# A change to a kernel

A Trainium2 kernel in Tile for eight cores. Each change is traced through the code before it is run; then its result is given, and at the end why.

## The inputs

From the reference program:

~~~python
kernel_name = 'mk_flamingo_gated_d2_seqx_r8_683344'
~~~

The reference program's inputs, by name, type and shape, before any split over the cores:

~~~text
x: bfloat16 [8, 128, 256]
ctx_1024: bfloat16 [8, 128, 128]
fside_BxSx2_0: bfloat16 [8, 128, 2]
g_xattn: bfloat16 [2]
g_ffn: bfloat16 [2]
L0_xattn_Wq: bfloat16 [256, 2048]
L0_xattn_Wk: bfloat16 [128, 2048]
L0_xattn_Wv: bfloat16 [128, 2048]
L0_xattn_Wo: bfloat16 [2048, 256]
L0_xattn_gq: bfloat16 [128]
L0_xattn_gk: bfloat16 [128]
L0_ffn_W_up: bfloat16 [1024, 256]
L0_ffn_W_gate: bfloat16 [1024, 256]
L0_ffn_W_down: bfloat16 [256, 1024]
L1_xattn_Wq: bfloat16 [256, 256]
L1_xattn_Wkv: bfloat16 [128, 512]
L1_xattn_Wout: bfloat16 [256, 256]
L1_xattn_bout: bfloat16 [256]
L1_ffn_gate_w: bfloat16 [8, 256]
L1_ffn_w_gate: bfloat16 [8, 256, 176]
L1_ffn_w_up: bfloat16 [8, 256, 176]
L1_ffn_w_down: bfloat16 [8, 176, 256]
~~~

## The kernel

This version passes the check below.

~~~python
import math
from contextlib import ExitStack
import numpy as np
from concourse import mybir
F32 = mybir.dt.float32
BF = mybir.dt.bfloat16
H16 = mybir.dt.float16
A = mybir.AluOpType
ACT = mybir.ActivationFunctionType
AX = mybir.AxisListType
_ALL = ("core_a", "core_b", "hbm")
GROUPS = [list(range(8))]
def input_shard_spec():
    return {
        "x": (_ALL, None, None),
        "ctx_1024": (_ALL, None, None),
        "fside_BxSx2_0": (_ALL, None, None),
        "L0_ffn_W_up": (_ALL, None),
        "L0_ffn_W_gate": (_ALL, None),
        "L0_ffn_W_down": (None, _ALL),
    }
def _tables():
    p = np.arange(128)
    ident = np.eye(128, dtype=np.float32)
    one = np.ones((128, 16), np.float32)
    mask = np.zeros((128, 32), np.float32)
    for h in range(32):
        i, j = h // 12, h % 12
        mask[8 * j : 8 * j + 8, h] = 1.0
        mask[96 + j if i < 2 else (64 + j if j < 4 else 92 + j), h] = 1.0
    esel = np.zeros((128, 1408), np.float32)
    for e in range(8):
        esel[e, e * 176 : (e + 1) * 176] = 1.0
    t16 = np.concatenate([ident, one, mask], 1).astype(np.float16)
    return t16, esel.astype(np.float16)
HOP = {"PE": 0.06, "ACT": 0.15, "DVE": 0.13, "POOL": 0.1, "NET": 0.0}
CROSS = 0.19
SLACK = 0.0
EPS = 0.3
class Plan:
    POOLS = {"b": 6, "c": 1}
    def __init__(self):
        self.ops = []
    def __call__(self, eng, dur, f, *deps, ready=0.0, new=None, use=()):
        users = set(use) | ({new} if new else set())
        self.ops.append([eng, dur, f, [d for d in deps if d is not None], ready, new, users])
        return len(self.ops) - 1
    def lag(self, a, b):
        return HOP[self.ops[b][0]] if self.ops[a][0] == self.ops[b][0] else CROSS
    def run(self):
        ops, n = self.ops, len(self.ops)
        after = [[] for _ in ops]
        for i, o in enumerate(ops):
            for d in o[3]:
                after[d].append(i)
        rank = [0.0] * n
        for i in range(n - 1, -1, -1):
            rank[i] = ops[i][1] + (SLACK if ops[i][0] == "NET" else 0.0) + max([self.lag(i, j) + rank[j] for j in after[i]], default=0.0)
        users = {}
        for i, o in enumerate(ops):
            for k in o[6]:
                users.setdefault(k, []).append(i)
        end, free, left = {}, {}, set(range(n))
        taken = {k: [] for k in self.POOLS}
        def start(i):
            eng, _, _, deps, ready, new, _ = ops[i]
            if any(d not in end for d in deps):
                return None
            t = max([ready, free.get(eng, 0.0)] + [end[d] + self.lag(d, i) for d in deps])
            if new:
                pool = "c" if new[:2] == "c:" else "b"
                if len(taken[pool]) >= self.POOLS[pool]:
                    old = users[taken[pool][-self.POOLS[pool]]]
                    if any(u not in end for u in old):
                        return None
                    t = max([t] + [end[u] + CROSS for u in old])
            return t
        while left:
            cand = {}
            for i in left:
                t = start(i)
                if t is not None:
                    cand.setdefault(ops[i][0], []).append((-rank[i], i, t))
            best = None
            for c in cand.values():
                pick, limit = None, 1e9
                for _, i, t in sorted(c):
                    if t + ops[i][1] <= limit + EPS:
                        if pick is None or t < pick[0] - 1e-9:
                            pick = (t, i)
                        limit = min(limit, t)
                if best is None or pick[0] < best[0]:
                    best = pick
            t, i = best
            left.discard(i)
            end[i] = t + ops[i][1]
            if ops[i][0] != "NET":
                free[ops[i][0]] = end[i]
            if ops[i][5]:
                taken["c" if ops[i][5][:2] == "c:" else "b"].append(ops[i][5])
            if ops[i][2] is not None:
                ops[i][2]()
def kernel(tc, ins, outs):
    nc = tc.nc
    out = outs[0]
    t16_np, te_np = _tables()
    d16 = nc.inline_tensor(t16_np, name="tab_half")
    de = nc.inline_tensor(te_np, name="tab_experts")
    V, S, G, PE = nc.vector, nc.scalar, nc.gpsimd, nc.tensor
    with (
        tc.sbuf_pool(name="sb", bufs=1) as sb,
        tc.sbuf_pool(name="wk", bufs=4) as wk,
        tc.psum_pool(name="pb", bufs=6) as pb,
        tc.psum_pool(name="pt", bufs=1) as pt,
        tc.psum_pool(name="py", bufs=1) as py,
        tc.manual_schedule(),
        ExitStack() as stack,
    ):
        def P(shape=(128, 512), dt=F32):
            return pb.tile(list(shape), dt, name="bank", tag="bank")
        shelf = pt.tile([128, 512], F32, name="shelf")
        cols = shelf[:, 0:64]
        def SM(w, dt=F32):
            v = shelf[:, 64:192]
            return v[:, :w] if dt == F32 else v.bitcast(dt)[:, :w]
        def J(ap):
            return ap.rearrange("p (j t) -> p j t", t=128)
        def sbt(shape, dt, name):
            return sb.tile(shape, dt, name=name)
        xb = sbt([128, 256], BF, "xb")
        ctx = sbt([128, 128], BF, "ctx")
        t16 = sbt([128, 176], H16, "t16")
        esel = sbt([128, 1408], H16, "esel")
        pos = sbt([128, 2], BF, "pos")
        gqk = sbt([128, 2], F32, "gqk")
        gates = sbt([128, 4], F32, "gates")
        wsh = sbt([128, 3, 256], BF, "wsh")
        wq = [sbt([128, 2, 512], BF, f"wq{c}") for c in range(4)]
        wk_ = [sbt([128, 512], BF, f"wk{c}") for c in range(4)]
        wv = [sbt([128, 512], BF, f"wv{c}") for c in range(4)]
        wo = [sbt([128, 4, 256], BF, f"wo{c}") for c in range(4)]
        def load_k(eng, c):
            eng.dma_start(out=wk_[c][:], in_=ins["L0_xattn_Wk"][:, c * 512 : (c + 1) * 512])
        def load_q(eng, c):
            eng.dma_start(out=wq[c][:], in_=ins["L0_xattn_Wq"][:, c * 512 : (c + 1) * 512].rearrange("(a p) n -> p a n", p=128))
        def load_v(eng, c):
            eng.dma_start(out=wv[c][:], in_=ins["L0_xattn_Wv"][:, c * 512 : (c + 1) * 512])
        nc.sync.dma_start(out=xb[:], in_=ins["x"][0])
        nc.scalar.dma_start(out=pos[:], in_=ins["fside_BxSx2_0"][0])
        G.dma_start(out=ctx[:], in_=ins["ctx_1024"][0])
        nc.sync.dma_start(out=t16[:], in_=d16[:, :])
        load_q(nc.scalar, 0)
        load_k(nc.sync, 0)
        G.dma_start(out=gates[:, 0:2], in_=ins["g_xattn"].rearrange("(o n) -> o n", o=1).to_broadcast([128, 2]))
        G.dma_start(out=gates[:, 2:4], in_=ins["g_ffn"].rearrange("(o n) -> o n", o=1).to_broadcast([128, 2]))
        nc.sync.dma_start(out=wsh[:, 0, :], in_=ins["L0_ffn_W_up"][:, :])
        nc.sync.dma_start(out=wsh[:, 1, :], in_=ins["L0_ffn_W_gate"][:, :])
        nc.sync.dma_start(
            out=wsh[:, 2, :].rearrange("p (a e) -> p a e", a=2),
            in_=ins["L0_ffn_W_down"].rearrange("(a p) e -> p a e", p=128),
        )
        load_v(nc.sync, 0)
        w1kv = sbt([128, 512], BF, "w1kv")
        nc.sync.dma_start(out=w1kv[:], in_=ins["L1_xattn_Wkv"][:, :])
        for c in range(1, 4):
            load_k(nc.sync, c)
            load_q(nc.sync, c)
            load_v(nc.sync, c)
        for c in range(4):
            nc.sync.dma_start(out=wo[c][:], in_=ins["L0_xattn_Wo"][c * 512 : (c + 1) * 512, :].rearrange("(a p) n -> p a n", p=128))
        w1q = sbt([128, 2, 256], BF, "w1q")
        w1o = sbt([128, 2, 256], BF, "w1o")
        bo = sbt([128, 256], BF, "bo")
        gw = sbt([128, 256], BF, "gw")
        mg = sbt([128, 2, 1408], BF, "mg")
        mu = sbt([128, 2, 1408], BF, "mu")
        md = sbt([128, 11, 256], BF, "md")
        nc.sync.dma_start(out=w1q[:], in_=ins["L1_xattn_Wq"].rearrange("(a p) n -> p a n", p=128))
        nc.sync.dma_start(out=w1o[:], in_=ins["L1_xattn_Wout"].rearrange("(a p) n -> p a n", p=128))
        nc.sync.dma_start(out=bo[:], in_=ins["L1_xattn_bout"].rearrange("(o n) -> o n", o=1).to_broadcast([128, 256]))
        V.memset(gw[:], 0.0)
        nc.sync.dma_start(out=gw[0:8, :], in_=ins["L1_ffn_gate_w"][:, :])
        nc.sync.dma_start(out=esel[:], in_=de[:, :])
        def load_experts():
            for a in range(2):
                for t, k in ((mg, "L1_ffn_w_gate"), (mu, "L1_ffn_w_up")):
                    nc.sync.dma_start(
                        out=t[:, a, :].rearrange("p (e f) -> p e f", e=8),
                        in_=ins[k][:, a * 128 : (a + 1) * 128, :].rearrange("e p f -> p e f"),
                    )
            nc.sync.dma_start(out=md[:], in_=ins["L1_ffn_w_down"].rearrange("e f d -> (e f) d").rearrange("(a p) d -> p a d", p=128))
        KR = (4.0, 6.6, 8.2, 9.8)
        QR = (4.3, 7.4, 9.0, 10.6)
        VR = (5.8, 7.8, 9.4, 11.0)
        OR = (11.8, 12.6, 13.4, 14.2)
        ident = t16[:, 0:128]
        ones = t16[:, 128:129]
        mask = t16[:, 144:176]
        def spread(col):
            return col.to_broadcast([128, 128])
        cst = sbt([128, 2], F32, "cst")
        onesf = sbt([128, 128], F32, "onesf")
        v1 = sbt([128, 32, 9], H16, "v1")
        wte = sbt([128, 128], H16, "wte")
        warm = sbt([128, 512], H16, "warm")
        freq = sbt([128, 2, 2, 2, 2], F32, "freq")
        phase = sbt([128, 16], F32, "phase")
        V.memset(warm[:], 0.0)
        V.memset(cst[:, 0:1], 1e-5)
        V.memset(cst[:, 1:2], -0.5)
        V.memset(phase[:, 0:8], 0.25)
        V.memset(phase[:, 8:16], 0.0)
        for i, f in enumerate((1.0, 0.01)):
            f = f / (2 * math.pi)
            V.memset(freq[:, 0, :, i, :], f)
            for w in range(2):
                V.memset(freq[:, 1, :, i, w : w + 1], f if w else -f)
        V.memset(onesf[:], 1.0)
        V.memset(v1[:], 1.0)
        V.memset(wte[:], 0.0)
        eps, mhalf = cst[:, 0:1], cst[:, 1:2]
        table = S.preload_act_table_set
        part = sbt([128, 3], F32, "part")
        allp = sbt([128, 8, 3], F32, "allp")
        tern = sbt([128, 768], BF, "tern")
        allw = sbt([128, 8, 768], BF, "allw")
        fin = sbt([128, 256], BF, "fin")
        every = sbt([128, 8, 256], BF, "every")
        cc = stack.enter_context(tc.collective(replica_groups=GROUPS, shared_outs=[allp[:], allw[:], every[:]], sems=6))
        def send(k, dst, src):
            inc = cc.remote_dma_broadcast_einops(dst, src, remote_sem=cc.sems[k], repeat="R p f -> S p R f")
            cc.wait_inc(cc.sems[k], inc, acquire=[dst])
        def heat(n):
            w = P()
            for _ in range(n):
                PE.matmul(w[:], lhsT=warm[:, 0:128], rhs=warm[:], start=True, stop=True)
        op = Plan()
        def hot(n, dep, name):
            op("PE", 0.263 * n, lambda: heat(n), dep, new=name)
        D = {}
        def layernorm(tag, xin, dep, pow_=False):
            st, ag, ve = sbt([128, 6], F32, f"st{tag}"), sbt([128, 2], F32, f"ag{tag}"), sbt([128, 2], F32, f"ve{tag}")
            xh, xT = sbt([128, 256], H16, f"xh{tag}"), sbt([128, 2, 128], H16, f"xT{tag}")
            r = ve[:, 1:2]
            h = op("DVE", 0.335, lambda: V.bn_stats(out=st[:], in_=xin), dep, ready=2.3)
            h = op("DVE", 0.075, lambda: V.bn_aggr(out=ag[:], in_=st[:]), h)
            if pow_:
                h = op("DVE", 0.07, lambda: V.tensor_scalar(out=ve[:, 0:1], in0=ag[:, 1:2], scalar1=1e-5, scalar2=None, op0=A.add), h)
                h = op("POOL", 0.5, lambda: G.tensor_tensor(out=r, in0=ve[:, 0:1], in1=mhalf, op=A.pow), h)
            else:
                h = op("ACT", 0.15, lambda: S.activation(ve[:, 0:1], ag[:, 1:2], ACT.Ln, bias=eps), h)
                h = op("ACT", 0.1, lambda: S.activation(r, ve[:, 0:1], ACT.Exp, scale=-0.5), h)
            rs = h
            h = op("DVE", 0.3, lambda: V.tensor_scalar(out=xh[:], in0=xin, scalar1=ag[:, 0:1], scalar2=r, op0=A.subtract, op1=A.mult), h)
            return to_cols(xh, xT, h), xT, rs, (ag[:, 0:1], r)
        def to_cols(src, dst, dep):
            d = {}
            key = f"c:T{dep}"
            def tr():
                d["t"] = SM(256, H16)
                for a in range(2):
                    PE.transpose(d["t"][:, a * 128 : (a + 1) * 128], src[:, a * 128 : (a + 1) * 128], ident)
            h = op("PE", 0.13, tr, dep, new=key)
            return op("DVE", 0.2, lambda: V.tensor_copy(dst[:], J(d["t"])), h, use=[key])
        table("silu_and_others")
        heat(6)
        ctxT = sbt([128, 128], BF, "ctxT")
        g = sbt([128, 1], F32, "g")
        turn = sbt([128, 16], F32, "turn")
        near = sbt([128, 16], F32, "near")
        csn = sbt([128, 16], H16, "csn")
        csr = sbt([128, 2, 16, 8], H16, "csr")
        CS = sbt([128, 2, 128], H16, "CS")
        tg = sbt([128, 4], F32, "tg")
        hf = sbt([128, 1], F32, "hf")
        def ctx_T():
            D["ctx"] = SM(128)
            PE.matmul(D["ctx"], lhsT=ctx[:], rhs=ident, start=True, stop=True)
        h_ctx = op("PE", 0.06, ctx_T, ready=3.5, new="c:ctx")
        h_ctx = op("DVE", 0.2, lambda: V.tensor_copy(ctxT[:], D["ctx"]), h_ctx, use=["c:ctx"])
        MAGIC = 12582912.0
        def angle(p):
            v = lambda t: t[:].rearrange("p (a c d) -> p a c d", a=2, c=2)[:, :, p, :]
            f = freq[:].rearrange("p a c i w -> p a c (i w)")[:, :, p, :]
            V.scalar_tensor_tensor(out=v(turn), in0=f, scalar=posf[:, p : p + 1], in1=v(phase), op0=A.mult, op1=A.add)
        posf = sbt([128, 2], F32, "posf")
        h = op("DVE", 0.07, lambda: V.tensor_copy(posf[:], pos[:]), ready=2.5)
        h = op("DVE", 0.2, lambda: (angle(0), angle(1)), h)
        h = op("DVE", 0.08, lambda: V.tensor_scalar(out=near[:], in0=turn[:], scalar1=MAGIC, scalar2=MAGIC, op0=A.add, op1=A.subtract), h)
        h = op("DVE", 0.07, lambda: V.tensor_tensor(out=turn[:], in0=turn[:], in1=near[:], op=A.subtract), h)
        h_sin = op("ACT", 0.11, lambda: S.activation(csn[:], turn[:], ACT.Sin, scale=6.283185), h, ready=3.0)
        h_t1 = op("ACT", 1.28, lambda: table("natural_log_exp_and_others"), h_sin)
        h = op("POOL", 0.15, lambda: G.tensor_scalar(out=tg[:], in0=gates[:], scalar1=30.0, scalar2=None, op0=A.min), ready=5.5)
        h = op("ACT", 0.1, lambda: S.activation(tg[:], tg[:], ACT.Exp, scale=2.0), h, h_t1)
        h = op("DVE", 0.07, lambda: V.tensor_scalar(out=tg[:], in0=tg[:], scalar1=1.0, scalar2=None, op0=A.add), h)
        h = op("DVE", 0.09, lambda: V.reciprocal(tg[:], tg[:]), h)
        h_tg = op("DVE", 0.07, lambda: V.tensor_scalar(out=tg[:], in0=tg[:], scalar1=-2.0, scalar2=1.0, op0=A.mult, op1=A.add), h)
        h_csr = op("POOL", 0.34, lambda: G.tensor_copy(csr[:], csn[:].rearrange("p (i d) -> p i d", i=2).unsqueeze(2).to_broadcast([128, 2, 16, 8])), h_sin)
        op("POOL", 0.18, lambda: G.tensor_scalar(out=hf[:], in0=tg[:, 3:4], scalar1=0.5, scalar2=None, op0=A.mult), h_tg)
        h_x, xT0, h_r, _ = layernorm(0, xb[:], None, pow_=True)
        def load_g():
            G.dma_start(out=gqk[:, 0:1], in_=ins["L0_xattn_gq"].rearrange("(p o) -> p o", o=1))
            G.dma_start(out=gqk[:, 1:2], in_=ins["L0_xattn_gk"].rearrange("(p o) -> p o", o=1))
        h = op("POOL", 1.1, load_g, h_r)
        h = op("NET", 2.0, None, h)
        h_g = op("POOL", 0.15, lambda: G.tensor_tensor(out=g[:], in0=gqk[:, 0:1], in1=gqk[:, 1:2], op=A.mult), h)
        INV = 1.0 / math.sqrt(128.0)
        D["y0"] = py.tile([128, 256], F32, name="y")
        def l0_chunk(c, prev):
            d = {}
            b = lambda k: f"{k}{c}"
            def w16(k):
                d[k] = wk.tile([128, 4, 128], H16, name=k)
                return d[k]
            def mm4(k, f):
                def run():
                    d[k] = P()
                    for j in range(4):
                        f(d[k][:, j * 128 : (j + 1) * 128], j)
                return run
            def rms(k):
                o = c * 12 + (0 if k == "k" else 4)
                def ssq():
                    for j in range(4):
                        PE.matmul(cols[:, o + j : o + j + 1], lhsT=d["s" + k][:, j, :], rhs=ones, start=True, stop=True)
                def ln():
                    d["l" + k] = wk.tile([128, 4], F32, name="l" + k)
                    S.activation(d["l" + k][:], cols[:, o : o + 4], ACT.Ln, scale=1.0 / 128.0, bias=eps)
                def ex():
                    d["c" + k] = wk.tile([128, 4], H16, name="c" + k)
                    S.activation(d["c" + k][:], d["l" + k][:], ACT.Exp, scale=-0.5)
                return ssq, ln, ex
            def side(k, mm, dur, dep, ready, sq_eng):
                h = op("PE", dur, mm, dep, ready=ready, new=b(k + "p"))
                h = op("ACT", 0.478, lambda: S.activation(w16(k + "r")[:], J(d[k + "p"][:]), ACT.Copy), h, h_t1, use=[b(k + "p")])
                eng, t = (V, 0.335) if sq_eng == "DVE" else (G, 1.1)
                h_raw = h
                h = op(sq_eng, t, lambda: eng.tensor_tensor(out=w16("s" + k)[:], in0=d[k + "r"][:], in1=d[k + "r"][:], op=A.mult), h)
                ssq, ln, ex = rms(k)
                h = op("PE", 0.12, ssq, h, new="c:" + b("ss" + k))
                h = op("ACT", 0.15, ln, h, use=["c:" + b("ss" + k)])
                h = op("ACT", 0.1, ex, h)
                h = op("PE", 0.264, mm4("R" + k, lambda o, j: PE.matmul(o, lhsT=spread(d["c" + k][:, j : j + 1]), rhs=ident, start=True, stop=True)), h, new=b("R" + k))
                if k == "k":
                    return op("DVE", 0.663, lambda: V.scalar_tensor_tensor(out=w16("kh")[:], in0=d["kr"][:], scalar=g[:], in1=J(d["Rk"][:]), op0=A.mult, op1=A.mult), h, h_raw, h_g, use=[b("Rk")])
                return op("DVE", 0.602, lambda: V.tensor_tensor(out=w16("qh")[:], in0=d["qr"][:], in1=J(d["Rq"][:]), op=A.mult), h, h_raw, use=[b("Rq")])
            def kmm(o, j):
                PE.matmul(o, lhsT=wk_[c][:, j * 128 : (j + 1) * 128], rhs=ctxT[:], start=True, stop=True)
            def qmm(o, j):
                for a in range(2):
                    PE.matmul(o, lhsT=wq[c][:, a, j * 128 : (j + 1) * 128], rhs=xT0[:, a, :], start=(a == 0), stop=(a == 1))
            h_k = side("k", mm4("kp", kmm), 0.264, h_ctx, KR[c], "POOL")
            h_q = side("q", mm4("qp", qmm), 0.53, h_x, QR[c], "DVE" if c == 0 else "POOL")
            def scoresT(o, j):
                PE.matmul(o, lhsT=d["kh"][:, j, :], rhs=d["qh"][:, j, :], start=(j == 0), stop=False, skip_group_check=True)
            def rowmax():
                d["m"] = wk.tile([128, 4], H16, name="mx")
                V.tensor_reduce(out=d["m"][:], in_=J(d["sc"][:]), axis=AX.X, op=A.max, negate=True)
            def submax():
                for j in range(4):
                    PE.matmul(d["st"][:, j * 128 : (j + 1) * 128], lhsT=spread(d["m"][:, j : j + 1]), rhs=ident, start=False, stop=(j == 3), skip_group_check=True)
            h_s = op("PE", 0.264, mm4("sc", lambda o, j: PE.matmul(o, lhsT=d["qh"][:, j, :], rhs=d["kh"][:, j, :], start=True, stop=True)), h_k, h_q, new=b("sc"))
            h_m = op("DVE", 0.6, rowmax, h_s, use=[b("sc")])
            h_t = op("PE", 0.264, mm4("st", scoresT), h_s, new=b("st"))
            h = op("PE", 0.264, submax, h_m, h_t, use=[b("st")])
            h_e = op("ACT", 0.478, lambda: S.activation(w16("pT")[:], J(d["st"][:]), ACT.Exp, scale=INV), h, use=[b("st")])
            def vmm():
                d["vp"] = P()
                PE.matmul(d["vp"][:], lhsT=ctxT[:], rhs=wv[c][:], start=True, stop=True)
            h = op("PE", 0.264, vmm, h_ctx, ready=VR[c], new=b("vp"))
            h_v = op("ACT", 0.478, lambda: S.activation(w16("vt")[:], J(d["vp"][:]), ACT.Copy), h, use=[b("vp")])
            o = c * 12 + 8
            def sums():
                for j in range(4):
                    PE.matmul(cols[:, o + j : o + j + 1], lhsT=d["pT"][:, j, :], rhs=ones, start=True, stop=True)
            def recip():
                d["ri"] = wk.tile([128, 4], H16, name="ri")
                with nc.allow_low_precision("fp16 row scale"):
                    V.reciprocal(d["ri"][:], cols[:, o : o + 4])
            h = op("PE", 0.12, sums, h_e, new="c:" + b("sm"))
            h = op("DVE", 0.09, recip, h, use=["c:" + b("sm")])
            h_a = op("PE", 0.264, mm4("op", lambda o_, j: PE.matmul(o_, lhsT=d["vt"][:, j, :], rhs=d["pT"][:, j, :], start=True, stop=True)), h_e, h_v, new=b("op"))
            h_o = op("ACT", 0.478, lambda: S.activation(w16("or")[:], J(d["op"][:]), ACT.Copy), h_a, use=[b("op")])
            h = op("PE", 0.264, mm4("rs", lambda o_, j: PE.matmul(o_, lhsT=spread(d["ri"][:, j : j + 1]), rhs=ident, start=True, stop=True)), h, h_a, new=b("rs"))
            h = op("DVE", 0.602, lambda: V.tensor_tensor(out=w16("on")[:], in0=d["or"][:], in1=J(d["rs"][:]), op=A.mult), h, h_o, use=[b("rs")])
            def wout():
                for j in range(4):
                    PE.matmul(D["y0"][:], lhsT=d["on"][:, j, :], rhs=wo[c][:, j, :], start=(c == 0 and j == 0), stop=(c == 3 and j == 3))
            return op("PE", 0.53, wout, h, prev, ready=OR[c]), h_e, h_o
        h_y, l0_act = None, []
        for c in range(4):
            h_y, h_e, h_o = l0_chunk(c, h_y)
            l0_act += [h_e, h_o]
        tot = sbt([128, 3], F32, "tot")
        scl = sbt([128, 3], F32, "scl")
        thr = sbt([128, 6], F32, "thr")
        gt = sbt([128, 3, 256], BF, "gt")
        lt = sbt([128, 3, 256], BF, "lt")
        neg = sbt([128, 3, 256], BF, "neg")
        nsu = sbt([128, 1], F32, "nsu")
        fs = sbt([128, 1], F32, "fs")
        h = op("DVE", 0.87, lambda: V.tensor_reduce(out=part[:], in_=wsh[:], axis=AX.X, op=A.add, apply_absolute_value=True), ready=5.8)
        h = op("POOL", 0.1, lambda: send(0, allp[:], part[:]), h)
        h = op("NET", 2.6, None, h)
        h = op("DVE", 0.1, lambda: V.tensor_reduce(out=tot[:], in_=allp[:].rearrange("p r f -> p f r"), axis=AX.X, op=A.add), h)
        h = op("PE", 0.45, lambda: PE.matmul(cols[:, 48:51], lhsT=onesf[:], rhs=tot[:], start=True, stop=True), h, new="c:tot")
        h = op("DVE", 0.07, lambda: V.tensor_scalar(out=scl[:], in0=cols[:, 48:51], scalar1=1.0 / (1024 * 256), scalar2=1e-8, op0=A.mult, op1=A.add), h, use=["c:tot"])
        h_scl = h
        h1 = op("DVE", 0.07, lambda: V.tensor_scalar(out=thr[:, 0:3], in0=scl[:], scalar1=0.5, scalar2=None, op0=A.mult), h)
        h2 = op("DVE", 0.07, lambda: V.tensor_scalar(out=thr[:, 3:6], in0=scl[:], scalar1=-0.5, scalar2=None, op0=A.mult), h)
        h_nsu = op("POOL", 0.18, lambda: G.tensor_scalar(out=nsu[:], in0=scl[:, 0:1], scalar1=-1.0, scalar2=None, op0=A.mult), h_scl)
        h = op("POOL", 0.15, lambda: G.tensor_tensor(out=fs[:], in0=scl[:, 1:2], in1=scl[:, 2:3], op=A.mult), h_scl)
        h_fs = op("POOL", 0.15, lambda: G.tensor_tensor(out=fs[:], in0=fs[:], in1=tg[:, 2:3], op=A.mult), h, h_tg)
        hs = []
        for i in range(3):
            a_ = op("DVE", 0.196, lambda i=i: V.tensor_scalar(out=gt[:, i, :], in0=wsh[:, i, :], scalar1=thr[:, i : i + 1], scalar2=None, op0=A.is_gt), h1)
            b_ = op("DVE", 0.196, lambda i=i: V.tensor_scalar(out=lt[:, i, :], in0=wsh[:, i, :], scalar1=thr[:, 3 + i : 4 + i], scalar2=None, op0=A.is_lt), h2)
            hs += [a_, b_]
        hn = [
            op("POOL", 0.62, lambda i=i: G.tensor_tensor(out=neg[:, i, :], in0=lt[:, i, :], in1=gt[:, i, :], op=A.subtract), hs[2 * i], hs[2 * i + 1])
            for i in range(3)
        ]
        def tern_T():
            D["tp"] = P((128, 768), BF)
            for i in range(6):
                PE.transpose(D["tp"][:, i * 128 : (i + 1) * 128], neg[:, i // 2, (i % 2) * 128 : (i % 2 + 1) * 128], identb[:])
        identb = sbt([128, 128], BF, "identb")
        h_idb = op("POOL", 0.3, lambda: G.tensor_copy(identb[:], ident), ready=3.2)
        h = op("PE", 0.4, tern_T, *hn, h_idb, new="tp")
        h = op("DVE", 0.465, lambda: V.tensor_copy(tern[:], D["tp"][:]), h, use=["tp"])
        def hold():
            for t in (mg, mu):
                G.memset(t[0:1, :, 0:1], 0.0)
        h = op("POOL", 0.1, lambda: send(1, allw[:], tern[:]), h)
        op("SP", 1.0, load_experts, op("POOL", 0.06, hold, h))
        h_w = op("NET", 5.6, None, h)
        w1qs = sbt([128, 2, 256], BF, "w1qs")
        w1ks = sbt([128, 256], BF, "w1ks")
        k1 = sbt([128, 3, 128], H16, "k1")
        q1 = sbt([128, 3, 128], H16, "q1")
        kbd = sbt([128, 32, 128], H16, "kbd")
        peak = [sbt([128, 128], H16, f"peak{i}") for i in range(4)]
        V.memset(k1[:], 1.0)
        V.memset(q1[:], 0.0)
        for t in peak:
            V.memset(t[:], 0.0)
        ROWS = (96, 96, 64)
        gwT = sbt([128, 2, 128], BF, "gwT")
        gsum = sbt([128, 8], F32, "gsum")
        def rot():
            D["cs"] = P((128, 256))
            for i in range(2):
                PE.matmul(D["cs"][:, i * 128 : (i + 1) * 128], lhsT=csr[:, i].rearrange("p n d -> p (n d)"), rhs=ident, start=True, stop=True)
        LATE = 6.0
        h = op("PE", 0.11, rot, h_csr, ready=LATE, new="cs")
        h_CS = op("DVE", 0.33, lambda: V.tensor_copy(CS[:], J(D["cs"][:])), h, use=["cs"])
        def swap(dst, src, i):
            G.tensor_copy(dst.rearrange("p (n w) -> p n w", w=2)[:, :, i : i + 1], src.rearrange("p (n w) -> p n w", w=2)[:, :, 1 - i : 2 - i])
        hk, hq = [], []
        for i in range(2):
            hk.append(op("POOL", 0.24, lambda i=i: swap(w1ks[:], w1kv[:, 0:256], i), ready=6.5))
            hq.append(op("POOL", 0.38, lambda i=i: swap(w1qs[:].rearrange("p a n -> p (a n)"), w1q[:].rearrange("p a n -> p (a n)"), i), ready=15.5))
        def rope(name, i):
            n, o = ROWS[i], (i % 2) * 256
            D["rt", name, i] = tmp = wk.tile([128, 2, 128], H16, name="rt")
            V.tensor_tensor(out=tmp[:n], in0=D[name, i // 2][:n, o : o + 256].rearrange("p (s t) -> p s t", s=2), in1=CS[:n], op=A.mult)
        def rope2(name, i, dst):
            n, tmp = ROWS[i], D["rt", name, i]
            V.tensor_tensor(out=dst[:n, i, :], in0=tmp[:n, 0, :], in1=tmp[:n, 1, :], op=A.add)
        def k1_mm(i):
            if i != 1:
                D["k1p", i // 2] = P((128, 512 if i == 0 else 256))
            for s_, w in ((0, w1kv), (1, w1ks)):
                o = (i % 2) * 256 + s_ * 128
                PE.matmul(D["k1p", i // 2][: ROWS[i], o : o + 128], lhsT=w[:, i * 96 : i * 96 + ROWS[i]], rhs=ctxT[:], start=True, stop=True)
        h_bd = []
        h = None
        for i in range(3):
            h = op("PE", 0.132, lambda i=i: k1_mm(i), h_ctx, h, h_CS, *hk, new=None if i == 1 else f"k1p{i // 2}", use=[f"k1p{i // 2}"])
            h1 = op("DVE", 0.33, lambda i=i: rope("k1p", i), h, h_CS, use=[f"k1p{i // 2}"])
            h1 = op("DVE", 0.13, lambda i=i: rope2("k1p", i, k1), h1)
            for gi in range(3 * i, min(3 * i + 3, 8)):
                h_bd.append(op(
                    "POOL", 1.0,
                    lambda i=i, gi=gi: G.tensor_tensor(
                        out=kbd[:, gi * 4 : gi * 4 + 4, :],
                        in0=k1[:, i, :].unsqueeze(1).to_broadcast([128, 4, 128]),
                        in1=mask[:, gi * 4 : gi * 4 + 4].unsqueeze(2).to_broadcast([128, 4, 128]),
                        op=A.mult,
                    ), h1,
                ))
        def v1_mm():
            D["v1p"] = P((128, 256))
            PE.matmul(D["v1p"][:], lhsT=ctxT[:], rhs=w1kv[:, 256:512], start=True, stop=True)
        h = op("PE", 0.11, v1_mm, h_ctx, ready=8.0, new="v1p")
        h_v1 = op("ACT", 0.27, lambda: S.activation(v1[:, :, 0:8], D["v1p"][:].rearrange("p (h d) -> p h d", h=32), ACT.Copy), h, use=["v1p"])
        l0_act.append(h_v1)
        x1 = sbt([128, 256], F32, "x1")
        h_x1 = op("DVE", 0.4, lambda: V.scalar_tensor_tensor(out=x1[:], in0=D["y0"][:], scalar=tg[:, 0:1], in1=xb[:], op0=A.mult, op1=A.add), h_y)
        hot(8, h_y, "heat1")
        h_x, xT1, h_r, _ = layernorm(1, x1[:], h_x1)
        h_t2 = op("ACT", 1.28, lambda: table("silu_and_others"), h_r, *l0_act)
        def gw_T():
            D["gwp"] = P((128, 256))
            for a in range(2):
                PE.matmul(D["gwp"][:, a * 128 : (a + 1) * 128], lhsT=gw[:, a * 128 : (a + 1) * 128], rhs=ident, start=True, stop=True)
        def gw_sum():
            D["gws"] = P((128, 8))
            for a in range(2):
                PE.matmul(D["gws"][:], lhsT=ones[:].to_broadcast([128, 128]), rhs=gwT[:, a, 0:8], start=(a == 0), stop=(a == 1))
        h = op("PE", 0.13, gw_T, h_x, new="gwp")
        h_gw = op("DVE", 0.33, lambda: V.tensor_copy(gwT[:], J(D["gwp"][:])), h, use=["gwp"])
        h = op("PE", 0.06, gw_sum, h_gw, new="gws")
        h_gs = op("DVE", 0.07, lambda: V.tensor_scalar(out=gsum[:], in0=D["gws"][:], scalar1=-1.0, scalar2=None, op0=A.mult), h, use=["gws"])
        def y1_new():
            D["y1"] = py.tile([128, 256], F32, name="y")
        ffn = {}
        def up_mm(i, c):
            def run():
                ffn[i, c] = P()
                for j in range(4):
                    for a in range(2):
                        PE.matmul(ffn[i, c][:, j * 128 : (j + 1) * 128], lhsT=allw[:, c * 4 + j, i * 256 + a * 128 : i * 256 + (a + 1) * 128], rhs=xT1[:, a, :], start=(a == 0), stop=(a == 1))
            return op("PE", 0.53, run, h_x, h_w, new=f"ffn{i}{c}")
        su = [sbt([128, 4, 128], H16, f"su{c}") for c in range(2)]
        hd = [sbt([128, 4, 128], H16, f"hd{c}") for c in range(2)]
        hu_ = [up_mm(0, 0), up_mm(0, 1)]
        hg_ = [up_mm(1, 0), up_mm(1, 1)]
        h_y = None
        hsu = []
        for c in range(2):
            h1 = op("ACT", 0.571, lambda c=c: S.activation(su[c][:], J(ffn[0, c][:]), ACT.Silu, scale=nsu[:]), hu_[c], h_t2, h_nsu, use=[f"ffn0{c}"])
            hsu.append(h1)
            h2 = op("DVE", 0.602, lambda c=c: V.tensor_tensor(out=hd[c][:], in0=su[c][:], in1=J(ffn[1, c][:]), op=A.mult), h1, hg_[c], use=[f"ffn1{c}"])
            def down(c=c):
                if c == 0:
                    y1_new()
                for j in range(4):
                    PE.matmul(D["y1"][:], lhsT=hd[c][:, j, :], rhs=allw[:, c * 4 + j, 512:768], start=(c == 0 and j == 0), stop=(c == 1 and j == 3))
            h_y = op("PE", 0.53, down, h2, h_y, h_x1)
        x2 = sbt([128, 256], F32, "x2")
        h_x2 = op("DVE", 0.4, lambda: V.scalar_tensor_tensor(out=x2[:], in0=D["y1"][:], scalar=fs[:], in1=x1[:], op0=A.mult, op1=A.add), h_y, h_fs)
        h_t3 = op("ACT", 1.28, lambda: table("natural_log_exp_and_others"), *hsu)
        hot(8, h_y, "heat2")
        h_x, xT2, h_r, _ = layernorm(2, x2[:], h_x2)
        hot(1, h_x - 1, "heat3")
        op.ops[h_r - 1][3].append(h_t3)
        def q1_mm(i):
            if i != 1:
                D["q1p", i // 2] = P((128, 512 if i == 0 else 256))
            for s_, w in ((0, w1q), (1, w1qs)):
                o = (i % 2) * 256 + s_ * 128
                for b in range(2):
                    PE.matmul(D["q1p", i // 2][: ROWS[i], o : o + 128], lhsT=w[:, b, i * 96 : i * 96 + ROWS[i]], rhs=xT2[:, b, :], start=(b == 0), stop=(b == 1))
        h, h_q1 = h_x, []
        for i in range(3):
            h = op("PE", 0.264, lambda i=i: q1_mm(i), h, h_CS, *hq, new=None if i == 1 else f"q1p{i // 2}", use=[f"q1p{i // 2}"])
            h1 = op("DVE", 0.33, lambda i=i: rope("q1p", i), h, h_CS, use=[f"q1p{i // 2}"])
            h_q1.append(op("DVE", 0.13, lambda i=i: rope2("q1p", i, q1), h1))
        INV8 = 1.0 / math.sqrt(8.0)
        o1 = sbt([128, 256], H16, "o1")
        hot(3, h, "heat4")
        def slot(gi):
            return (gi // 3, gi // 3, 96 + 4 * (gi % 3)) if gi < 6 else (2, gi - 4, (64, 96)[gi - 6])
        def l1_scores(gi):
            i, m, o = slot(gi)
            def scores():
                if gi == 0:
                    D["o1", 0] = py.tile([128, 144], F32, name="y")[:]
                    D["o1", 1] = shelf[:, 64:208]
                D["sc", gi] = P()
                n = ROWS[i]
                PE.matmul(D["sc", gi][:], lhsT=q1[:n, i, :], rhs=kbd[:n, gi * 4 : gi * 4 + 4, :].rearrange("p j t -> p (j t)"), start=True, stop=True)
            def rowmax():
                V.tensor_reduce(out=peak[m][:, o : o + 4], in_=J(D["sc", gi][:]), axis=AX.X, op=A.max, negate=True)
            h = op("PE", 0.264, scores, h_q1[i], h_bd[gi], h_x2, new=f"Lsc{gi}")
            return op("DVE", 0.6, rowmax, h, use=[f"Lsc{gi}"])
        def l1_rows(m, rows, deps, readers):
            i, key = min(m, 2), f"c:pk{deps[0]}"
            def tr():
                D["pk", m] = SM(128, H16)
                PE.transpose(D["pk", m], peak[m][:], ident)
            h = op("PE", 0.066, tr, *deps, new=key)
            return op("ACT", 0.16, lambda: S.activation(q1[rows, i, :], D["pk", m][rows, :], ACT.Copy), h, *readers, use=[key])
        def l1_group(gi, dep):
            i, m, o = slot(gi)
            n = (108, 108, 68, 100)[m] if gi else 100
            def scoresT():
                D["st", gi] = P()
                for j in range(4):
                    PE.matmul(D["st", gi][:, j * 128 : (j + 1) * 128], lhsT=kbd[:n, gi * 4 + j, :], rhs=q1[:n, i, :], start=True, stop=True)
            def expo():
                D["pT", gi] = wk.tile([128, 4, 128], H16, name="p1T")
                S.activation(D["pT", gi][:], J(D["st", gi][:]), ACT.Exp, scale=INV8)
            def av():
                for j in range(4):
                    h = gi * 4 + j
                    PE.matmul(D["o1", gi // 4][:, h % 16 * 9 : (h % 16 + 1) * 9], lhsT=D["pT", gi][:, j, :], rhs=v1[:, h, :], start=True, stop=True)
            h = op("PE", 0.264, scoresT, dep, new=f"Lst{gi}")
            last_st[0] = h
            h_e = op("ACT", 0.478, expo, h, use=[f"Lst{gi}"])
            key = {"new": "c:o1"} if gi == 4 else {"use": ["c:o1"]} if gi > 4 else {}
            return op("PE", 0.12, av, h_e, h_v1, hav[-1] if hav else None, **key), h_e
        last_st = [None]
        h_m = [l1_scores(gi) for gi in range(8)]
        hav, hex_ = [], []
        for m, rows, gs in ((0, slice(96, 108), (0,)), (0, slice(96, 108), (1, 2)), (1, slice(96, 108), (3, 4, 5)), (2, slice(64, 68), (6,)), (3, slice(96, 100), (7,))):
            h = l1_rows(m, rows, [h_m[gi] for gi in gs], last_st if gs[0] == 1 else [])
            for gi in gs:
                a_, e_ = l1_group(gi, h)
                hav.append(a_)
                hex_.append(e_)
        r1 = sbt([128, 32, 1], F32, "r1")
        o1T = sbt([128, 2, 128], H16, "o1T")
        h_y = None
        def o1_T(a):
            D[("oT", a)] = P((128, 128), H16)
            PE.transpose(D[("oT", a)][:], o1[:, a * 128 : (a + 1) * 128], ident)
        def w1_out(a):
            if a == 0:
                D["y2"] = P((128, 256))
                PE.matmul(D["y2"][:], lhsT=ident, rhs=bo[:], start=True, stop=False)
            PE.matmul(D["y2"][:], lhsT=o1T[:, a, :], rhs=w1o[:, a, :], start=False, stop=(a == 1))
        for a in range(2):
            hh = slice(a * 16, (a + 1) * 16)
            v = lambda a=a: D["o1", a].rearrange("p (h e) -> p h e", e=9)
            held = ["c:o1"] if a else []
            h = op("DVE", 0.165, lambda hh=hh, v=v: V.reciprocal(r1[:, hh, :], v()[:, :, 8:9]), *hav[a * 4 : a * 4 + 4], use=held)
            h = op("DVE", 0.2, lambda hh=hh, a=a, v=v: V.tensor_tensor(out=o1[:, a * 128 : (a + 1) * 128].rearrange("p (h d) -> p h d", h=16), in0=v()[:, :, 0:8], in1=r1[:, hh, :].to_broadcast([128, 16, 8]), op=A.mult), h, use=held)
            h = op("PE", 0.06, lambda a=a: o1_T(a), h, new=f"oT{a}")
            h = op("DVE", 0.13, lambda a=a: V.tensor_copy(o1T[:, a, :], D[("oT", a)][:]), h, use=[f"oT{a}"])
            h_y = op("PE", 0.2, lambda a=a: w1_out(a), h, h_y, last_st[0], new="y2" if a == 0 else None, use=["y2"])
        x3 = sbt([128, 256], F32, "x3")
        h_x3 = op("DVE", 0.4, lambda: V.scalar_tensor_tensor(out=x3[:], in0=D["y2"][:], scalar=tg[:, 1:2], in1=x2[:], op0=A.mult, op1=A.add), h_y, use=["y2"])
        h_x, xT3, h_r, (m3, r3) = layernorm(3, x3[:], h_x3)
        x3h = sbt([128, 2, 256], H16, "x3h")
        x3T = sbt([128, 4, 128], H16, "x3T")
        lg = sbt([128, 8], F32, "lg")
        top = sbt([128, 8], F32, "top")
        mid = sbt([128, 1], F32, "mid")
        keep = sbt([128, 8], F32, "keep")
        th = sbt([128, 8], F32, "th")
        wT = sbt([128, 128], H16, "wT")
        def x3_T():
            D["x3T"] = P((128, 512), H16)
            for k in range(4):
                PE.transpose(D["x3T"][:, k * 128 : (k + 1) * 128], x3h[:, k // 2, (k % 2) * 128 : (k % 2 + 1) * 128], ident)
        def logits():
            D["lg"] = P((128, 8))
            for k in range(4):
                PE.matmul(D["lg"][:], lhsT=x3T[:, k, :], rhs=gwT[:, k % 2, 0:8], start=(k == 0), stop=(k == 3))
        hot(5, h_y, "heat5")
        h = op("ACT", 0.3, lambda: S.activation(x3h[:, 0, :], x3[:], ACT.Copy), h_x3)
        h = op("DVE", 0.335, lambda: V.tensor_tensor(out=x3h[:, 1, :], in0=x3[:], in1=x3h[:, 0, :], op=A.subtract), h, h_r - 2)
        h = op("PE", 0.27, x3_T, h, new="x3T")
        h = op("DVE", 0.33, lambda: V.tensor_copy(x3T[:], J(D["x3T"][:])), h, use=["x3T"])
        h = op("PE", 0.12, logits, h, h_gw, new="lg")
        h_t4 = op("ACT", 1.28, lambda: table("silu_and_others"), h_r, *hex_)
        h_lg = op("DVE", 0.08, lambda: V.scalar_tensor_tensor(out=lg[:], in0=gsum[:], scalar=m3, in1=D["lg"][:], op0=A.mult, op1=A.add), h, h_gs, use=["lg"])
        h = op("DVE", 0.07, lambda: V.max(top[:], lg[:]), h_lg)
        h_mid = op("DVE", 0.13, lambda: V.tensor_scalar(out=mid[:], in0=top[:, 0:1], scalar1=top[:, 1:2], scalar2=-0.5, op0=A.add, op1=A.mult), h)
        h_mid = op("DVE", 0.1, lambda: V.tensor_tensor(out=mid[:], in0=mid[:], in1=r3, op=A.mult), h_mid, h_r)
        h_keep = op("DVE", 0.13, lambda: V.tensor_scalar(out=keep[:], in0=lg[:], scalar1=top[:, 1:2], scalar2=None, op0=A.is_ge), h)
        h = op("ACT", 0.25, lambda: S.activation(th[:], lg[:], ACT.Tanh, bias=mid[:], scale=r3), h_mid, h_t4)
        h = op("DVE", 0.08, lambda: V.scalar_tensor_tensor(out=wte[:, 0:8], in0=th[:], scalar=1.0, in1=keep[:], op0=A.add, op1=A.mult), h, h_keep)
        def w_T():
            D["wT"] = SM(128, H16)
            PE.transpose(D["wT"], wte[:], ident)
        h = op("PE", 0.06, w_T, h, h_x, new="c:wT")
        h_wT = op("DVE", 0.13, lambda: V.tensor_copy(wT[:], D["wT"]), h, use=["c:wT"])
        NT = (4, 4, 3)
        gu = {}
        def gu_mm(i, c):
            def run():
                gu[i, c] = P()
                for j in range(NT[c]):
                    for a in range(2):
                        f0 = (c * 4 + j) * 128
                        PE.matmul(gu[i, c][:, j * 128 : (j + 1) * 128], lhsT=(mg, mu)[i][:, a, f0 : f0 + 128], rhs=xT3[:, a, :], start=(a == 0), stop=(a == 1))
            return run
        sg = [sbt([128, 512], H16, f"sg{c}") for c in range(3)]
        ws = [sbt([128, 512], H16, f"ws{c}") for c in range(3)]
        sw = [sbt([128, 512], H16, f"sw{c}") for c in range(3)]
        hw = [sbt([128, 512], H16, f"hw{c}") for c in range(3)]
        hgs, hus = [], []
        for c in range(3):
            hgs.append(op("PE", 0.132 * NT[c], gu_mm(0, c), h_x, new=f"gu0{c}"))
            hus.append(op("PE", 0.132 * NT[c], gu_mm(1, c), h_x, hgs[-1], new=f"gu1{c}"))
        h_y = None
        def route(c):
            def run():
                D["wp", c] = P()
                for j in range(NT[c]):
                    f0 = (c * 4 + j) * 128
                    PE.matmul(D["wp", c][:, j * 128 : (j + 1) * 128], lhsT=esel[:, f0 : f0 + 128], rhs=wT[:], start=True, stop=True)
            return run
        def down(c):
            def run():
                if c == 0:
                    D["y3"] = py.tile([128, 256], F32, name="y")
                for j in range(NT[c]):
                    PE.matmul(D["y3"][:], lhsT=hw[c][:, j * 128 : (j + 1) * 128], rhs=md[:, c * 4 + j, :], start=(c == 0 and j == 0), stop=(c == 2 and j == NT[c] - 1))
            return run
        for c in range(3):
            n = NT[c] * 128
            h_sg = op("ACT", 0.1 + n * 0.00074, lambda c=c, n=n: S.activation(sg[c][:, :n], gu[0, c][:, :n], ACT.Silu), hgs[c], h_t4, use=[f"gu0{c}"])
            h = op("PE", 0.066 * NT[c], route(c), h_wT, new=f"wp{c}")
            h = op("ACT", 0.1 + n * 0.00074, lambda c=c, n=n: S.activation(ws[c][:, :n], D["wp", c][:, :n], ACT.Copy), h, use=[f"wp{c}"])
            h1 = op("DVE", 0.07 + n * 0.00104, lambda c=c, n=n: V.tensor_tensor(out=sw[c][:, :n], in0=sg[c][:, :n], in1=gu[1, c][:, :n], op=A.mult), h_sg, hus[c], use=[f"gu1{c}"])
            h = op("DVE", 0.07 + n * 0.00052, lambda c=c, n=n: V.tensor_tensor(out=hw[c][:, :n], in0=sw[c][:, :n], in1=ws[c][:, :n], op=A.mult), h, h1)
            h_y = op("PE", 0.132 * NT[c], down(c), h, h_y)
        h = op("DVE", 0.4, lambda: V.scalar_tensor_tensor(out=fin[:], in0=D["y3"][:], scalar=hf[:], in1=x3[:], op0=A.mult, op1=A.add), h_y)
        op.run()
        for i in range(4):
            pp = slice(i * 32, (i + 1) * 32)
            send(2 + i, every[pp, :, :], fin[pp, :])
        for i in range(4):
            pp = slice(i * 32, (i + 1) * 32)
            (nc.sync, nc.scalar)[i % 2].dma_start(out=out[:, pp, :].rearrange("b p f -> p b f"), in_=every[pp, :, :])
~~~

## The check

Each version is built for the chip and then run in the instruction-level simulator with its race detector on. The run must end, and the outputs must be finite and agree with the reference within bounds. A version can fail by a data race, a semaphore race, a deadlock, NaN or inf, wrong values, a read of memory that it has not written, or a refusal by the build. The simulator fills memory that was never written with NaN and refuses most reads of bytes that still belong to an earlier tile. Tile gives a tile its slot at its first write; tiles of one tag take their slots in the order in which the code first writes them, while other ready work may be reordered; a deadlock over slots is found when the kernel is built.

## Change 1, to the kernel above

~~~diff
--- before.py
+++ after.py
@@ -36,7 +36,29 @@
 HOP = {"PE": 0.06, "ACT": 0.15, "DVE": 0.13, "POOL": 0.1, "NET": 0.0}
 CROSS = 0.19
 SLACK = 0.0
-EPS = 0.3
+EPS = 0.2
+ORDER = (
+    8.4, 2.01, 0.58, 0, -2.4, -4.86, -17.08, 0.45, 7.87, -6.7, -11.15, 0, 7.01, 11.29, 5.19, 7.99, 16.63, 8.13, -4.66,
+    5.22, 33.37, 2.15, 22.43, -0.42, -2.88, 16.1, 1.3, 5.56, -2.61, 1.63, -4.68, -0.34, 16.63, 7.76, 7.06, -5.5,
+    -0.74, 0.54, 4.46, 5.1, -2.74, 1.13, -0.43, 15.22, -13.57, 26.58, 1.96, -0.58, -1.85, -12.28, -4.62, 1.31, -1.13,
+    -0.72, -7.35, -7.99, -3.66, 0.95, -0.72, 0, -8.88, 44.91, -6.83, 0, -0.72, 0, 22.5, 2.4, 1.88, 0, -4.72, 1.06,
+    -7.07, -2.37, -0.77, 20.59, 1.56, 0, -1.38, -0.24, -2.13, -3.56, -1.37, -1.67, -15.42, 0.91, 0.55, 10.55, -72.04,
+    -0.55, -2.18, -1.3, 5.88, 80.68, 0.7, 16.6, 0, -1.14, -3.13, -13.69, 0.52, 26.7, -7.88, -17.25, 10.14, -29.48,
+    -38.76, 0, -0.84, -9.57, 0, 0, 12.22, 6.39, 6.41, -9.06, 7.84, 1.89, -11.51, -3.84, 17.31, 0, 6.33, 8.41, 6.09, 0,
+    1.25, -3.33, -1.6, -9.01, 1.78, 4.5, 0, 0, 0.14, -4.01, -1.24, -0.62, 12.73, -0.8, -0.65, 0, -4.62, 0, 0.93, 3.36,
+    -4.57, 2.25, -22.59, -9.24, -4.91, -7.31, -6.93, -7.64, -0.97, -5.97, 7.63, -10.16, -2.6, -18, -0.86, 0, 0, 3.97,
+    -13.29, -3.37, -1.91, -17.33, -22.19, -8.88, -4.27, -3.29, -9.09, -5.21, -5.35, -3.65, -9.99, -9.29, 0.97, -14.84,
+    -5.78, -16.73, -12.08, -26.62, -14.23, 2.26, -10.84, -17, -19.47, -24.67, -17.9, -2.06, -5.19, -19.44, 12.01,
+    0.05, -1.52, 4.24, 16.49, 11.26, 6.3, 6.06, 4.14, 3.45, 3.93, 26.88, -4.05, -6.34, 3.43, 13.97, 0.09, 60.56,
+    14.69, 7, 3.41, 13.64, 9.61, 10.29, 8.41, -3.63, 4.96, -2.24, 3.96, 3.04, 7.23, 0, 9.2, -5.31, 2.67, -3.19, -7.32,
+    0.2, 0, 0, 18.62, -5.66, 0, -38.75, -1.75, 11.83, -5.76, -11.52, 0.1, 2.07, -5.73, -13.16, -37.26, -15.43, -4.64,
+    -1.1, 10.67, 1.33, -2.62, 1.99, -25.71, -60.95, -8.93, -20.77, -5.94, -2.17, -7.06, -8.92, 0.6, -6.3, 5.66, -8.98,
+    -4.63, 5.75, 15.23, -2.63, -3.95, -5.76, 2.77, 3.62, -13.79, -4.38, -2.24, 0.59, 4.36, -4.82, 0.25, -2.61, -3.44,
+    4.01, 8.99, 0.78, 2.22, 0.98, -1.9, -11.54, -6.57, 0.58, -8.05, -0.74, -2.66, -30.9, 5.85, -8.87, 3.38, -2.77,
+    -17.09, 8.09, 23.62, 3.57, 0.19, 3.29, 6.74, -2.62, -0.8, 3.27, 6.56, 16.66, -4.83, -0.08, 15.31, 1.26, 1.42,
+    -3.81, 6.95, -0.13, -5.54, -0.29, 17.42, 2.28, 2.79, 2.79, 23.32, 2.28, 2.22, 7.62, -14.65, 5.59, 2.73, 18.83,
+    11.86, 3.31, 4.36, 0, 14.44, -8.25, 5.01, 30.07, -12.81, 8.44, -16.2, -2.38, -46.79, -0.81, -3.07, 3.26, 0,
+)
 class Plan:
     POOLS = {"b": 6, "c": 1}
     def __init__(self):
@@ -56,6 +78,7 @@
         rank = [0.0] * n
         for i in range(n - 1, -1, -1):
             rank[i] = ops[i][1] + (SLACK if ops[i][0] == "NET" else 0.0) + max([self.lag(i, j) + rank[j] for j in after[i]], default=0.0)
+        rank = [a + b for a, b in zip(rank, ORDER)]
         users = {}
         for i, o in enumerate(ops):
             for k in o[6]:
~~~

### Trace

1. The diff, in order.
 - `EPS = 0.3` becomes `0.2`: a scheduler tolerance on the host side.
 - `ORDER` is a new tuple of floats.
 - `rank = [a + b for a, b in zip(rank, ORDER)]` shifts each op's priority.
 No shape, index, semaphore, tag or operand changes. What moves is the order in which `op.run()` calls the lambdas, and so the order of writes, first writes of `bank`, `rt`, `p1T`, `y`, and uses of `shelf`.

2. Does the tuple's length match? `zip` truncates, and a short list would make `rank[i]` raise an IndexError. The op count:
 - ctx 2, angles with Sin and table 6, tg 5, csr and hf 2, first layernorm 7, g 3: 25.
 - `l0_chunk`: 8 + 8 + 5 + 2 + 2 + 4 + 1 = 30, times four: 145.
 - Scale section 11, thresholds 6, neg 3, identb/tern 3, send/hold/SP/NET 4: 172.
 - rot/CS 2, swaps 4, k1 9 + 8, v1 2: 197.
 - x1, heat1, layernorm 7, table, gw 4, up 4, ffn 6: 221. x2, table, heat2, layernorm 7, heat3: 232.
 - q1 9, heat4, scores 16, rows 10 and groups 24: 292.
 - Output loop 10, x3, layernorm 7, heat5, 5 ops to logits, table, 9 ops to wT: 326. gu 6, loop 18, fin: 351.
 The rows of `ORDER` hold 19, 17, 17, 19, 17, 17, 20, 20, 18, 16, 15, 17, 19, 18, 17, 17, 17, 17, 17, 17, which is 351. The lists match one to one.

3. Can a shifted rank break a stated dependency? `if any(d not in end for d in deps): return None` keeps every listed producer earlier, whatever the rank. Negative ranks only sort later. Tile derives semaphores from accesses in the order they are written, so a reordering is harmful only where an access, a read or a write, relied on rank alone, or where slots form a cycle.

4. Unlisted reads: `tg`. `x1` reads `tg[:, 0:1]` with dependency `h_y` only. The tg ops (indices 8 to 12) get 7.87, -6.7, -11.15, 0, 7.01, so the Exp and the add fall behind. Could they land after `x1`? They can start near 5.5 us. ACT takes a filler in any gap, since a 0.1 us op passes `t + ops[i][1] <= limit + EPS`. Chunk weights arrive as late as `ready=OR[3]` = 14.2, and before `x1` the chain rs, on, wout leaves ACT idle for roughly 2 us and DVE for close to 1 us; the tg remainder on DVE is 0.23 us plus hops. The order is likely sound by timing, not by a listed edge. This stays the weakest read for values.

5. Other unlisted reads. `fin` reads `hf`, whose op has rank about 5.4 on POOL; POOL is idle for the entire last third, so `hf` precedes `fin` by a wide margin. `gu_mm` reads `mg` and `mu` without an edge to `load_experts`. The `hold` op has base rank about 1.3 and gets -8.88, but it fills POOL gaps; some kbd ops get even lower shifts (-26.62, -24.67). `gu_mm` needs the fourth layernorm, long after POOL runs empty, and `run` emits the earliest start across engines. The load is therefore written first and Tile orders the matmuls behind it.

6. Tables. `t2` waits for `h_r` and `l0_act`, `t3` for `*hsu`, `t4` for `h_r` and `*hex_`; the third layernorm's Ln gets `h_t3` by `op.ops[h_r - 1][3].append(h_t3)`. The tg Exp has no edge before `t2`, but `t2` follows `x1`, so step 4 covers it.

7. PSUM banks. `P()` calls follow emission order, and `if any(u not in end for u in old): return None` refuses a seventh bank until every user of the bank six back has been emitted. For `bank` Tile thus meets no release behind its allocation. `y0`, `y1`, `o1` and `y3` share one slot; `h_x1` guards `down`, `h_x2` guards `scores`, and `y3` follows the x3 chain.

8. The shelf: `c:o1` is taken by av 4 and held until the second output half, which needs av 6 and 7, which need the row transposes of m = 2 and 3, also in pool `c`. If av 4 came before either transpose, `best` would stay None and `t, i = best` would raise. The shifts: av 4 +4.36, m=2 transpose -3.44, m=3 transpose +0.98, row max 6 -60.95, row max 7 -20.77. Row maxes 7 and 6 thus come last on DVE. Row maxes 1 and 2 get -13.16 and -15.43, while 3, 4, 5 stay near zero, so av 1 and 2 are delayed too; av 4 chains behind them through `hav[-1]`. From row max 2, av 2 takes about 2.2 us (transpose, copy, scores, two 0.478 us Exps), while row maxes 7 and 6 take 1.2 us and a transpose about 0.25 us. The transposes therefore seem to fit first, with under 1 us of margin. This is an estimate.

9. SBUF rotations. The chunk tags have four tiles for four buffers. `rt` has six over four: the fifth first write is a q1 rope, long after the k1 `rope2` ops, which run in idle DVE time. `p1T` has eight over four: Exp 4 needs av 0 to have been read, and av 0 gets +0.6 with PE lightly loaded. No cycle shows.

10. `q1` rows: the second copy into rows 96:108 waits on `last_st`, so group 0's scores read before it. Group 7 reads rows 64:68, where the mask is zero and `V.memset(q1[:], 0.0)` gives finite data. Swapping m=2 and m=3 changes nothing.

11. Weighing. No certain fault appears. The riskiest points are the shelf hold of step 8, which would stop the build, and the `tg` read of step 4, which would give wrong values. The listed edges, the slot test in `start`, and idle time before `x1` favour a valid order. A pass is forecast.

Verdict before the run: it passes the check (chance of passing: 88 in 100).

### Result

The version deadlocked.

~~~text
concourse.bass_interp.DeadlockException: Deadlock detected!
Tile p1T_1002 (needed by I-1003, InstActivation from kernel.py::617) is waiting for a slot of tag 'p1T' (without tag= or offset=, a tile's tag is its name) of pool 'wk' (bufs=4); all of that tag's slots are held by p1T_968, p1T_972, p1T_980, p1T_993.
If the tiles on a line above must be live at the same time, raise bufs= for their tag or give some of them another tag.
Core 0, ins I-1010, InstActivation from kernel.py::617 deadlocked waiting for instruction I-1003, InstActivation from kernel.py::617 to start in instruction I-1010
Core 0, ins I-1011, InstMatmult from kernel.py::621 deadlocked waiting for instruction I-1003, InstActivation from kernel.py::617 to complete in instruction I-1011
Core 0, ins I-1012, InstMatmult from kernel.py::621 deadlocked waiting for instruction I-1003, InstActivation from kernel.py::617 to complete in instruction I-1012
Core 0, ins I-1012, InstMatmult from kernel.py::621 deadlocked waiting for instruction I-1011, InstMatmult from kernel.py::621 to start in instruction I-1012
Core 0, ins I-1013, InstMatmult from kernel.py::621 deadlocked waiting for instruction I-1011, InstMatmult from kernel.py::621 to start in instruction I-1013
Core 0, ins I-1014, InstMatmult from kernel.py::621 deadlocked waiting for instruction I-1012, Ins
~~~

## Trying a fix

The message says that p1T_1002, written by the Exp I-1003 of `expo`, finds all four `p1T` slots held by p1T_968, p1T_972, p1T_980 and p1T_993. A slot is freed by that group's `av`, and `hav[-1]` chains the eight `av` ops in group order, while nothing orders the Exps. `ORDER` lowers row maxes 1 and 2 by 13.16 and 15.43, so later groups' Exps precede those of groups 1 and 2. The holders are likely later groups; I-1003 is likely Exp 1, and I-1011 and I-1012 belong to `av` 1. Holders wait for `av` 1, which waits for I-1003. The message is cut after I-1014. Eight live tiles need eight places: one `sb` tile per group supplies them under any order, whereas a new edge would undo part of the chosen order.

~~~diff
--- before.py
+++ after.py
@@ -614,5 +614,5 @@
                     PE.matmul(D["st", gi][:, j * 128 : (j + 1) * 128], lhsT=kbd[:n, gi * 4 + j, :], rhs=q1[:n, i, :], start=True, stop=True)
             def expo():
-                D["pT", gi] = wk.tile([128, 4, 128], H16, name="p1T")
+                D["pT", gi] = sbt([128, 4, 128], H16, f"p1T{gi}")
                 S.activation(D["pT", gi][:], J(D["st", gi][:]), ACT.Exp, scale=INV8)
             def av():
~~~

With a name per group, each tile is written once in its own slot, so no Exp waits for an `av`. The eight tiles take 8 KiB per partition instead of 4 KiB, against a rough total of 160 KiB, so space should hold. The `rt` tiles were passed before p1T_1002, and the chunk tags have four tiles for four slots. What remains is a hidden read of `tg`, `mg` or `mu` before its write; the idle time before those reads makes that unlikely. Chance of passing: 90 in 100.

The patched version passed the check.

The run confirms that one tile per group ends the slot wait; the patched version was not run on a chip. It cures the fault and gives up no overlap, only 4 KiB per partition. "later groups' Exps precede those of groups 1 and 2" is unproven: which groups hold the slots is a guess. "Eight live tiles need eight places" does not show that this order needs eight: nothing printed shows all eight tiles live at once, and fewer places suffice when avs free slots in time.

## Why change 1 failed

The rule, from the code and the message: when a fifth p1T tile is written, the av of at least one of the four before it must be able to run without the fifth. `Plan` counts only `POOLS = {"b": 6, "c": 1}`, so no p1T limit reaches `start`. Before the change, only the unshifted ranks and `EPS = 0.3` kept the writing order within four slots.

On a chip. The build stops while the instructions are being ordered, so no program exists and nothing reaches a chip.

The trace in hindsight. Step 9 went wrong: "`p1T` has eight over four: Exp 4 needs av 0 to have been read, and av 0 gets +0.6 with PE lightly loaded. No cycle shows." It assumed that the Exps are written in group order. Slots go by first write, and the order of writing is exactly what `ORDER` changes. Step 8 had already noted that row maxes 1 and 2 fall behind 3, 4 and 5, which lets the Exps of later groups come first, but the fact was not carried into the slot count.

The op for `expo` has no `new`, which showed that `start` never holds it back for a p1T slot; step 11's reliance on "the slot test in `start`" covers only the banks and the shelf. The op count of 351 and the shifts quoted in step 8 recount correctly. The `tg` order of step 4 and the shelf hold of step 8, which step 11 ranked as the riskiest points, were only suspicions; the patched version keeps those lines and passed.

To carry over. When priorities are reordered, check each rotating tag that the scheduler does not model: list its first writes in the new order and see whether the readers, with any chain among them, can free a slot before one more tile than `bufs` is written.
